# A change to a kernel

A Trainium2 kernel in Tile for eight cores. Each change is traced through the code before it is run; then its result is given, and at the end why.

## The inputs

From the reference program:

~~~python
kernel_name = 'mk_vit_tower_d1_tok_img1024_r4_a1b711'
~~~

The reference program's inputs, by name, type and shape, before any split over the cores:

~~~text
x: bfloat16 [16, 512, 256, 4]
L0_tok_weight: bfloat16 [256, 4]
L0_tok_weighted_sum: bfloat16 [256, 256]
L0_attn_wq: bfloat16 [256, 1024]
L0_attn_wk: bfloat16 [256, 1024]
L0_attn_wv: bfloat16 [256, 1024]
L0_attn_wo: bfloat16 [1024, 256]
L0_attn_proj: bfloat16 [64, 64]
L0_attn_w1: bfloat16 [256, 1024]
L0_attn_b1: bfloat16 [1024]
L0_attn_w2: bfloat16 [1024, 256]
L0_attn_b2: bfloat16 [256]
L0_attn_g1: bfloat16 [256]
L0_attn_beta1: bfloat16 [256]
L0_attn_g2: bfloat16 [256]
L0_attn_beta2: bfloat16 [256]
L0_ffn_gate_w: bfloat16 [9, 256]
L0_ffn_dyn_gate_w: bfloat16 [8, 128, 256]
L0_ffn_dyn_up_w: bfloat16 [8, 128, 256]
L0_ffn_dyn_down_w: bfloat16 [8, 256, 128]
L0_ffn_sh_gate_w: bfloat16 [1, 512, 256]
L0_ffn_sh_up_w: bfloat16 [1, 512, 256]
L0_ffn_sh_down_w: bfloat16 [1, 256, 512]
~~~

## The kernel

This version passes the check below.

~~~python
import concourse.bass as bass
from concourse import mybir
F32 = mybir.dt.float32
BF = mybir.dt.bfloat16
HF = mybir.dt.float16
ALU = mybir.AluOpType
ACT = mybir.ActivationFunctionType
AX = mybir.AxisListType
EPS = 1e-5
CAP = 1280.0
GROUPS = [list(range(8))]
def input_shard_spec():
    return {}
def kernel(tc, ins, outs):
    nc = tc.nc
    out = outs[0]
    V, S, G, T = nc.vector, nc.scalar, nc.gpsimd, nc.tensor
    pid_s = nc.sync.partition_id()
    pid_v = nc.vector.partition_id()
    def order(later, earlier):
        tc.add_manual_dep(
            later.ins,
            earlier.ins.name,
            mybir.DependencyInfo(mybir.DependencyClass.NoSync, mybir.DependencyReason.DATA),
            reason="psum bank order",
        )
    with (
        tc.sbuf_pool(name="const", bufs=1) as cp,
        tc.sbuf_pool(name="wts", bufs=1) as wp,
        tc.sbuf_pool(name="stage", bufs=1) as sp,
        tc.sbuf_pool(name="act", bufs=1) as ap,
        tc.sbuf_pool(name="tmp", bufs=3) as tp,
        tc.psum_pool(name="ps", bufs=6) as pp,
        tc.psum_pool(name="po", bufs=1) as pp2,
    ):
        def ps(shape, dt=F32):
            return pp.tile(shape, dt, name="ps", tag="ps")
        xT = {}
        def load_x(w, t):
            x_sb = ap.tile([128, 8, 128], BF, name=f"xT{w}_{t}", tag="xT", bufs=6)
            nc.sync.dma_start_transpose(
                out=x_sb[:],
                in_=ins["x"][bass.ds(pid_s + 8 * w, 1), t * 128 : (t + 1) * 128, :, :].rearrange(
                    "a p i d -> (a p) (i d)"
                ),
            )
            xT[w, t] = x_sb
        def load_w(nm, pat, shape, **kw):
            t = wp.tile(shape, BF, name=nm)
            nc.sync.dma_start(out=t[:], in_=ins[nm].rearrange(pat, **kw))
            return t
        ws_raw = sp.tile([128, 2, 256], BF, name="ws_raw")
        nc.scalar.dma_start(out=ws_raw[:], in_=ins["L0_tok_weighted_sum"].rearrange("(a p) i -> p a i", p=128))
        wt_raw = sp.tile([128, 2, 4], BF, name="wt_raw")
        nc.scalar.dma_start(out=wt_raw[:], in_=ins["L0_tok_weight"].rearrange("(a p) d -> p a d", p=128))
        for t in range(4):
            load_x(0, t)
        wTs = {}
        for d in "qk":
            wTs[d] = ap.tile([128, 8, 256], BF, name=f"wT{d}", tag="big", bufs=6)
            nc.sync.dma_start_transpose(out=wTs[d][:], in_=ins[f"L0_attn_w{d}"][:, :])
        vraw = sp.tile([16, 128], BF, name="vraw")
        ident = cp.tile([128, 128], BF, name="ident")
        identh = cp.tile([128, 128], HF, name="identh")
        maskT = cp.tile([128, 128], BF, name="maskT")
        ones = cp.tile([128, 128], BF, name="ones")
        V.memset(ident[:], 0.0)
        V.memset(ones[:], 1.0)
        G.affine_select(
            out=ident[:], in_=ident[:], compare_op=ALU.not_equal, fill=1.0, base=0,
            pattern=[[-1, 128]], channel_multiplier=1,
        )
        V.tensor_copy(out=identh[:], in_=ident[:])
        identf = cp.tile([128, 128], F32, name="identf")
        G.tensor_copy(out=identf[:], in_=ident[:])
        pj = cp.tile([128, 128], BF, name="pj")
        G.memset(pj[:], 0.0)
        for a in range(2):
            G.dma_start(out=pj[a * 64 : (a + 1) * 64, a * 64 : (a + 1) * 64], in_=ins["L0_attn_proj"][:, :])
        for k, nm in enumerate(["L0_attn_g1", "L0_attn_beta1", "L0_attn_g2", "L0_attn_beta2"]):
            G.dma_start(out=vraw[2 * k : 2 * k + 2, :], in_=ins[nm].rearrange("(a p) -> a p", p=128))
        G.dma_start(out=vraw[8:16, :], in_=ins["L0_attn_b1"].rearrange("(a p) -> a p", p=128))
        b2b = cp.tile([128, 256], BF, name="b2b")
        G.dma_start(out=b2b[:], in_=ins["L0_attn_b2"].rearrange("(a c) -> a c", a=1).broadcast_to([128, 256]))
        graw = sp.tile([9, 256], BF, name="graw")
        G.dma_start(out=graw[:], in_=ins["L0_ffn_gate_w"][:, :])
        G.affine_select(
            out=maskT[:], in_=ones[:], compare_op=ALU.is_ge, fill=0.0, base=0,
            pattern=[[1, 128]], channel_multiplier=-1,
        )
        tri4 = cp.tile([128, 4, 8], F32, name="tri4")
        V.memset(tri4[:], 1.0)
        G.affine_select(
            out=tri4[:], in_=tri4[:], compare_op=ALU.is_ge, fill=0.0, base=0,
            pattern=[[-1, 4], [1, 8]], channel_multiplier=0,
        )
        ltab = cp.tile([128, 8, 8], F32, name="ltab")
        V.memset(ltab[:], 1.0)
        G.affine_select(
            out=ltab[:], in_=ltab[:], compare_op=ALU.is_gt, fill=0.0, base=0,
            pattern=[[1, 8], [-1, 8]], channel_multiplier=0,
        )
        mhalf = cp.tile([128, 2], F32, name="mhalf")
        V.memset(mhalf[:], -0.5)
        wv = load_w("L0_attn_wv", "(a p) c -> p a c", [128, 2, 1024], p=128)
        load_x(1, 0)
        load_x(1, 1)
        def evac(i, dst, src):
            if i % 2 == 0:
                V.tensor_copy(out=dst, in_=src)
            else:
                S.copy(out=dst, in_=src)
        bc = lambda a, shape: a.broadcast_to(shape)
        wprod = ap.tile([128, 2, 256, 4], F32, name="wprod", tag="big", bufs=6)
        wlo = ap.tile([128, 2, 256, 4], BF, name="wlo", tag="big", bufs=6)
        wpr = ap.tile([128, 2, 256, 4], HF, name="wpr", tag="big", bufs=6)
        wtok = wp.tile([128, 8, 256], HF, name="wtok")
        wtlo = ap.tile([128, 8, 256], BF, name="wtlo", tag="ms", bufs=1)
        def prep_tok():
            def flip(ok, src, dst, idn, dt):
                p = ps([128, 8, 128], dt)
                for k in range(8):
                    T.transpose(p[:, k, :], src[:, ok, k * 32 : (k + 1) * 32, :].rearrange("p i d -> p (i d)"), idn)
                evac(1 - ok, dst[:, :, ok * 128 : (ok + 1) * 128], p[:])
            for ok in range(2):
                V.tensor_tensor(
                    out=wprod[:, ok], in0=ws_raw[:, ok].unsqueeze(2).broadcast_to([128, 256, 4]),
                    in1=wt_raw[:, ok].unsqueeze(1).broadcast_to([128, 256, 4]), op=ALU.mult,
                )
                S.copy(out=wpr[:, ok], in_=wprod[:, ok])
            for ok in range(2):
                flip(ok, wpr, wtok, identh[:], HF)
                V.tensor_tensor(out=wlo[:, ok], in0=wprod[:, ok], in1=wpr[:, ok], op=ALU.subtract)
            for ok in range(2):
                flip(ok, wlo, wtlo, ident[:], BF)
        vec = wp.tile([128, 16], F32, name="vec")
        def prep_vec():
            p = ps([128, 16], BF)
            T.transpose(p[:], vraw[:], ident[0:16, 0:16])
            V.tensor_copy(out=vec[:], in_=p[:])
        def ln_r(src, scales):
            st = tp.tile([128, 6], F32, name="st", bufs=4)
            mv = tp.tile([128, 2], F32, name="mv", bufs=8)
            V.bn_stats(out=st[:], in_=src)
            V.bn_aggr(out=mv[:], in_=st[:])
            n = len(scales)
            v = tp.tile([128, 2], F32, name="rpv", bufs=4)
            r = tp.tile([128, 2], F32, name="rpr", bufs=8)
            for i, (a, b) in enumerate(scales):
                V.tensor_scalar(out=v[:, i : i + 1], in0=mv[:, 1:2], scalar1=a, scalar2=b, op0=ALU.mult, op1=ALU.add)
            G.tensor_tensor(out=r[:, 0:n], in0=v[:, 0:n], in1=mhalf[:, 0:n], op=ALU.pow)
            return mv, r
        def normalise(eng, dst, src, mv, r):
            eng.tensor_scalar(
                out=dst, in0=src, scalar1=mv[:, 0:1], scalar2=r, op0=ALU.subtract, op1=ALU.mult
            )
        def transpose_half(dst, src, hf, g=None):
            p = ps([128, 2, 256], HF)
            for tt in range(2):
                for dk in range(2):
                    T.transpose(
                        p[:, dk, tt * 128 : (tt + 1) * 128],
                        src[:, hf * 2 + tt, dk * 128 : (dk + 1) * 128], identh[:],
                    )
            ds_ = slice(hf * 256, hf * 256 + 256)
            if g is None:
                evac(hf, dst[:, :, ds_], p[:])
            else:
                S.activation(
                    out=dst[:, 0, ds_], in_=p[:, 0], func=ACT.Identity, scale=vec[:, g : g + 1],
                    bias=vec[:, g + 2 : g + 3],
                )
                V.tensor_scalar(
                    out=dst[:, 1, ds_], in0=p[:, 1], scalar1=vec[:, g + 1 : g + 2],
                    scalar2=vec[:, g + 3 : g + 4], op0=ALU.mult, op1=ALU.add,
                )
        h_sb, xh, h1T = {}, {}, {}
        def tok_ln1(w):
            hs = ap.tile([128, 4, 256], F32, name=f"h{w}")
            xhat = ap.tile([128, 4, 256], F32, name=f"xh{w}")
            n1 = ap.tile([128, 4, 256], HF, name=f"n1{w}", tag="n", bufs=2)
            hT = ap.tile([128, 2, 512], HF, name=f"h1T{w}", tag="hT", bufs=3)
            h_sb[w], xh[w], h1T[w] = hs, xhat, hT
            mvr = {}
            def mm(t):
                ph = ps([128, 256])
                for k in range(16):
                    T.matmul(
                        ph[:], lhsT=xT[w, t][:, k % 8, :], rhs=(wtok if k < 8 else wtlo)[:, k % 8, :],
                        start=(k == 0), stop=(k == 15),
                    )
                S.copy(out=hs[:, t], in_=ph[:])
                mvr[t] = ln_r(hs[:, t], [(1.0 + EPS, EPS * EPS), (1.0, EPS)])
            def nm(t):
                mv, r = mvr[t]
                normalise(V, n1[:, t], hs[:, t], mv, r[:, 0:1])
                normalise(G, xhat[:, t], hs[:, t], mv, r[:, 1:2])
            return [
                lambda: mm(0), lambda: mm(1), lambda: nm(0), lambda: mm(2), lambda: nm(1), lambda: mm(3),
                lambda: transpose_half(hT, n1, 0, 0), lambda: nm(2), lambda: nm(3),
                lambda: transpose_half(hT, n1, 1, 0),
            ]
        wf = {d: wp.tile([128, 2, 1024], BF, name=f"wf{d}") for d in "qk"}
        def fold_qk():
            def mm(d, half):
                for dk in range(2):
                    pf = ps([128, 512])
                    for c in range(4):
                        T.matmul(
                            pf[:, c * 128 : (c + 1) * 128], lhsT=wTs[d][:, half * 4 + c, dk * 128 : (dk + 1) * 128],
                            rhs=pj[:], start=True, stop=True,
                        )
                    evac(dk, wf[d][:, dk, half * 512 : (half + 1) * 512], pf[:])
            return [lambda d=d, half=half: mm(d, half) for half in range(2) for d in "kq"]
        qT, kT, vv, kts = {}, {}, {}, {}
        def qkv(w):
            hT = h1T[w]
            for dst, store in (("k", kT), ("q", qT)):
                store[w] = ap.tile([128, 8, 512], BF, name=f"{dst}T{w}", tag="big", bufs=6)
            v = ap.tile([128, 4, 16, 65], BF, name=f"v{w}", tag="v", bufs=2)
            G.memset(v[:, :, :, 64:65], 1.0)
            vv[w] = v
            kt = ap.tile([128, 4, 8, 128], BF, name=f"kt{w}", tag="big", bufs=6)
            kts[w] = kt
            pend = {}
            seq = [(dst, c) for c in range(8) for dst in "kq"]
            def qk_a(n):
                dst, c = seq[n]
                p = ps([128, 512])
                for dk in range(2):
                    T.matmul(
                        p[:], lhsT=wf[dst][:, dk, c * 128 : (c + 1) * 128], rhs=hT[:, dk, :],
                        start=(dk == 0), stop=(dk == 1),
                    )
                x1 = tp.tile([128, 512], BF, name="x1", bufs=3)
                e = tp.tile([128, 512], BF, name="e", bufs=3)
                S.activation(out=x1[:], in_=p[:], func=ACT.Identity, bias=1.0)
                V.tensor_scalar(out=e[:], in0=x1[:], scalar1=-1.0, scalar2=0.0, op0=ALU.add, op1=ALU.min)
                pend[n] = x1, e
            def qk_b(n):
                dst, c = seq[n]
                x1, e = pend.pop(n)
                S.activation(out=e[:], in_=e[:], func=ACT.Exp)
                o = (kT if dst == "k" else qT)[w]
                V.tensor_tensor(out=o[:, c, :], in0=x1[:], in1=e[:], op=ALU.max)
                if dst == "k":
                    nc.sync.dma_start_transpose(out=kt[:, :, c, :], in_=o[:, c, :])
            def vm(t, half):
                p = ps([128, 8, 64])
                for dk in range(2):
                    T.matmul(
                        p[:], lhsT=hT[:, dk, t * 128 : (t + 1) * 128],
                        rhs=wv[:, dk, half * 512 : (half + 1) * 512], start=(dk == 0), stop=(dk == 1),
                    )
                evac(half, v[:, t, half * 8 : (half + 1) * 8, 0:64], p[:])
            ch = []
            for n in range(16):
                ch.append(lambda n=n: qk_a(n))
                if n % 2 == 1:
                    ch.append(lambda n=n: vm(n // 4, n // 2 % 2))
                if n:
                    ch.append(lambda n=n: qk_b(n - 1))
            ch.append(lambda: qk_b(15))
            return ch
        hx, h2T = {}, {}
        def attn(w):
            q, k, v = qT[w], kT[w], vv[w]
            xx, hxx = xh[w], h_sb[w]
            hT = ap.tile([128, 2, 512], HF, name=f"h2T{w}", tag="hT", bufs=3)
            n2 = ap.tile([128, 4, 256], HF, name=f"n2{w}", tag="n", bufs=2)
            hx[w], h2T[w] = hxx, hT
            ams, ats, atTs, st, mvr = {}, {}, {}, {}, {}
            kt = kts[w]
            cs = lambda j: slice(j * 128, (j + 1) * 128)
            def PA(j, hg):
                pas = [ps([128, 4, 128]) for _ in range(2)]
                for c in range(4):
                    for par in range(2):
                        rs = slice(par * 64, par * 64 + 64)
                        T.matmul(
                            pas[par][:, c, :], lhsT=k[rs, hg * 4 + c, cs(j)], rhs=q[rs, hg * 4 + c, cs(j)],
                            start=True, stop=True,
                        )
                am = [tp.tile([128, 4, 128], BF, name="am", bufs=6) for _ in range(2)]
                V.tensor_tensor(
                    out=am[0][:], in0=pas[0][:], in1=maskT[:].unsqueeze(1).broadcast_to([128, 4, 128]), op=ALU.mult
                )
                S.copy(out=am[1][:], in_=pas[1][:])
                G.affine_select(
                    out=am[1][:], in_=am[1][:], compare_op=ALU.is_ge, fill=0.0, base=0,
                    pattern=[[0, 4], [1, 128]], channel_multiplier=-1,
                )
                ams[j, hg] = am
            def PO(j, hg):
                if hg == 0:
                    ats[j] = tp.tile([128, 8, 2, 64], HF, name="at", bufs=2)
                po = pp2.tile([128, 2, 512], F32, name="po")
                am = ams[j, hg]
                first = [None, None]
                if j > 0:
                    for c in range(4):
                        for par in range(2):
                            rs = slice(par * 64, par * 64 + 64)
                            m = T.matmul(
                                po[:, par, c * 65 : (c + 1) * 65], lhsT=q[rs, hg * 4 + c, cs(j)],
                                rhs=st[hg][rs, c, :], start=(c == 0), stop=False, skip_group_check=True,
                            )
                            if c == 0:
                                first[par] = m
                            else:
                                order(m, first[par])
                for par in range(2):
                    for c in range(4):
                        m = T.matmul(
                            po[:, par, c * 65 : (c + 1) * 65], lhsT=am[par][:, c, :],
                            rhs=v[:, j, 2 * (hg * 4 + c) + par, :], start=(j == 0), stop=True,
                            skip_group_check=True,
                        )
                        if first[par] is not None:
                            order(m, first[par])
                pv = po[:, :, 0:260].rearrange("p b (c e) -> p b c e", e=65)
                rd = tp.tile([128, 2, 4], F32, name="rd", bufs=4)
                V.tensor_scalar(out=rd[:], in0=pv[:, :, :, 64], scalar1=1e-6, scalar2=None, op0=ALU.add)
                V.reciprocal(out=rd[:], in_=rd[:])
                V.tensor_tensor(
                    out=ats[j][:, hg * 4 : hg * 4 + 4].rearrange("p c b e -> p b c e"), in0=pv[:, :, :, 0:64],
                    in1=rd[:].unsqueeze(3).broadcast_to([128, 2, 4, 64]), op=ALU.mult,
                )
            def PSK(j, hg):
                pS = ps([128, 4, 65])
                for c in range(4):
                    for par in range(2):
                        T.matmul(
                            pS[par * 64 : par * 64 + 64, c, :],
                            lhsT=kt[:, j, hg * 4 + c, par * 64 : par * 64 + 64],
                            rhs=v[:, j, 2 * (hg * 4 + c) + par, :], start=True, stop=True,
                        )
                s_ = tp.tile([128, 4, 65], BF, name="st_", bufs=5)
                if j == 0:
                    S.copy(out=s_[:], in_=pS[:])
                else:
                    V.tensor_tensor(out=s_[:], in0=pS[:], in1=st[hg][:], op=ALU.add)
                st[hg] = s_
            def AT(j):
                atT = tp.tile([128, 8, 128], HF, name="atT", bufs=2)
                p = ps([128, 8, 128], HF)
                for c in range(8):
                    T.transpose(p[:, c, :], ats[j][:, c], identh[:])
                S.copy(out=atT[:], in_=p[:])
                atTs[j] = atT
            def WO(j):
                pw = ps([128, 256])
                for c in range(8):
                    T.matmul(pw[:], lhsT=atTs[j][:, c, :], rhs=wo[:, c, :], start=(c == 0), stop=(c == 7))
                V.tensor_tensor(out=xx[:, j], in0=pw[:], in1=xx[:, j], op=ALU.add)
                mvr[j] = ln_r(xx[:, j], [(1.0, EPS)])
            def WN(j):
                mv, r = mvr[j]
                normalise(V, n2[:, j], xx[:, j], mv, r[:, 0:1])
                G.tensor_tensor(out=hxx[:, j], in0=xx[:, j], in1=hxx[:, j], op=ALU.add)
                G.tensor_tensor(out=hxx[:, j], in0=hxx[:, j], in1=b2b[:], op=ALU.add)
            P = lambda f_, *a: (lambda: f_(*a))
            ch = [P(PA, 0, 0), P(PA, 0, 1)]
            us = [(j, hg) for j in range(4) for hg in range(2)]
            for i, (j, hg) in enumerate(us):
                if i + 2 < 8:
                    ch.append(P(PA, *us[i + 2]))
                ch.append(P(PO, j, hg))
                if hg == 0:
                    if j > 0:
                        ch.append(P(AT, j - 1))
                    if j > 1:
                        ch.append(P(WN, j - 2))
                if j < 3:
                    ch.append(P(PSK, j, hg))
                if hg == 1:
                    if j > 0:
                        ch.append(P(WO, j - 1))
                    if j == 3:
                        ch.append(P(transpose_half, hT, n2, 0, 4))
            ch += [P(AT, 3), P(WN, 2), P(WO, 3), P(WN, 3), P(transpose_half, hT, n2, 1, 4)]
            return ch
        ho, yT, yTf = {}, {}, {}
        def mlp(w):
            gT = ap.tile([128, 8, 512], HF, name=f"gT{w}", tag="big", bufs=6)
            o = hx[w]
            hT = ap.tile([128, 2, 512], HF, name=f"yT{w}", tag="hT", bufs=3)
            ho[w], yT[w] = o, hT
            mvr, ys = {}, {}
            def up(f):
                p = ps([128, 512])
                for dk in range(2):
                    T.matmul(
                        p[:], lhsT=w1[:, dk, f * 128 : (f + 1) * 128], rhs=h2T[w][:, dk, :],
                        start=(dk == 0), stop=(dk == 1),
                    )
                S.activation(out=gT[:, f], in_=p[:], func=ACT.Gelu, bias=vec[:, 8 + f : 9 + f])
            def down(t):
                p = ps([128, 256])
                for f in range(8):
                    T.matmul(
                        p[:], lhsT=gT[:, f, t * 128 : (t + 1) * 128], rhs=w2[:, f, :], start=(f == 0), stop=(f == 7)
                    )
                V.tensor_tensor(out=o[:, t], in0=p[:], in1=o[:, t], op=ALU.add)
                mvr[t] = ln_r(o[:, t], [(1.0, EPS)])
            def nm(t):
                mv, r = mvr[t]
                ys[t] = tp.tile([128, 256], F32, name="y", bufs=3)
                normalise(V, ys[t][:], o[:, t], mv, r[:, 0:1])
            def flip(hf):
                p = ps([128, 2, 256])
                for tt in range(2):
                    for dk in range(2):
                        T.transpose(
                            p[:, dk, tt * 128 : (tt + 1) * 128], ys[hf * 2 + tt][:, dk * 128 : (dk + 1) * 128],
                            identf[:],
                        )
                yf = tp.tile([128, 2, 256], F32, name="yf", bufs=2)
                V.tensor_copy(out=yf[:], in_=p[:])
                S.copy(out=hT[:, :, hf * 256 : hf * 256 + 256], in_=p[:])
                yTf[w, hf] = yf
            P = lambda f_, *a: (lambda: f_(*a))
            return [P(up, f) for f in range(8)], [
                P(down, 0), P(down, 1), P(nm, 0), P(down, 2), P(nm, 1), P(down, 3), P(flip, 0), P(nm, 2), P(nm, 3),
                P(flip, 1),
            ]
        fl, rw, mk, pos = {}, {}, {}, {}
        SH = [128, 4, 4, 8]
        F2 = [128, 128]
        allc = [ap.tile([128, 8, 8], F32, name=f"allc{w}") for w in range(2)]
        box = []
        def route(w):
            f = ap.tile([128, 4, 9], F32, name=f"fl{w}")
            fl[w] = f
            s = tp.tile([128, 4, 8], F32, name="srt", bufs=2)
            D = tp.tile(F2, F32, name="D", bufs=2)
            Fm = tp.tile(F2, F32, name="Fm", bufs=2)
            EX = tp.tile(F2, F32, name="EX", bufs=2)
            ab = tp.tile([128, 4, 8], F32, name="ab", bufs=2)
            den = tp.tile([128, 4, 4], F32, name="den", bufs=2)
            Z = tp.tile([128, 4], F32, name="Z", bufs=2)
            Z2 = tp.tile([128, 4], F32, name="Z2", bufs=2)
            c = tp.tile([128, 4, 4], F32, name="cc", bufs=2)
            a = tp.tile(F2, F32, name="ta", bufs=2)
            b = tp.tile(F2, F32, name="tb", bufs=2)
            r = ap.tile([128, 4, 8], F32, name=f"rw{w}")
            mkk = ap.tile([128, 4, 8], BF, name=f"mk{w}")
            pm = tp.tile([128, 5, 8], BF, name="pm", bufs=2)
            cnt = ap.tile([128, 8], F32, name=f"cnt{w}")
            po = ap.tile([128, 4, 8], F32, name=f"pos{w}")
            rw[w], mk[w], pos[w] = r, mkk, po
            v4 = lambda x: x[:].rearrange("p (t k j) -> p t k j", t=4, k=4)
            sj = bc(s[:].unsqueeze(2), SH)
            sk = bc(s[:, :, 0:4].unsqueeze(3), SH)
            pcs = []
            def r1(hf):
                p = ps([128, 2, 16])
                prev = None
                for tt in range(2):
                    for dk in range(2):
                        m = T.matmul(
                            p[:, tt, 0:9], lhsT=yTf[w, hf][:, dk, tt * 128 : (tt + 1) * 128], rhs=gwT[:, dk, 0:9],
                            start=(dk == 0), stop=(dk == 1),
                        )
                        if prev is not None:
                            order(m, prev)
                        prev = m
                V.tensor_copy(out=f[:, 2 * hf : 2 * hf + 2], in_=p[:, :, 0:9])
            def r1b():
                for t in range(4):
                    V.max(out=s[:, t, :], in_=f[:, t, 0:8])
            def r2():
                V.tensor_tensor(out=v4(D), in0=sj, in1=sk, op=ALU.subtract)
                V.scalar_tensor_tensor(out=ab[:], in0=s[:], scalar=-1.0, in1=s[:], op0=ALU.mult, op1=ALU.max)
            def r2b():
                V.tensor_tensor(
                    out=v4(Fm), in0=bc(ab[:].unsqueeze(2), SH), in1=bc(ab[:, :, 0:4].unsqueeze(3), SH), op=ALU.max
                )
            def r2c():
                V.scalar_tensor_tensor(out=Fm[:], in0=Fm[:], scalar=-0.2, in1=D[:], op0=ALU.mult, op1=ALU.is_le)
                V.tensor_scalar(out=D[:], in0=D[:], scalar1=0.0, scalar2=None, op0=ALU.min)
                S.activation(out=a[:], in_=D[:], func=ACT.Tanh, scale=0.5)
                V.tensor_tensor(out=v4(Fm), in0=v4(Fm), in1=bc(tri4[:].unsqueeze(1), SH), op=ALU.mult)
            def r2d():
                V.tensor_tensor(out=v4(D), in0=bc(f[:, :, 0:8].unsqueeze(2), SH), in1=sk, op=ALU.is_equal)
                V.tensor_scalar(out=b[:], in0=a[:], scalar1=-1.0, scalar2=1.0, op0=ALU.mult, op1=ALU.add)
            def r2e():
                V.reciprocal(out=b[:], in_=b[:])
            def r2f():
                V.scalar_tensor_tensor(out=EX[:], in0=a[:], scalar=1.0, in1=b[:], op0=ALU.add, op1=ALU.mult)
                V.memset(c[:, :, 0], 0.0)
                V.memset(c[:, :, 1], 1.0)
            def r3():
                V.tensor_tensor(out=Fm[:], in0=Fm[:], in1=EX[:], op=ALU.mult)
                V.reduce_sum(out=Z[:], in_=v4(EX)[:, :, 0, :], axis=AX.X)
                V.tensor_scalar(out=c[:, :, 2], in0=v4(EX)[:, :, 0, 1], scalar1=1.0, scalar2=None, op0=ALU.add)
            def r3b():
                V.reduce_sum(out=den[:], in_=v4(Fm), axis=AX.X)
                V.tensor_scalar(out=Z[:], in0=Z[:], scalar1=0.75, scalar2=None, op0=ALU.mult)
                V.tensor_tensor(out=c[:, :, 3], in0=c[:, :, 2], in1=v4(EX)[:, :, 0, 2], op=ALU.add)
            def r3c():
                V.reciprocal(out=den[:], in_=den[:])
                V.tensor_tensor(out=c[:], in0=c[:], in1=bc(Z[:].unsqueeze(2), [128, 4, 4]), op=ALU.is_lt)
            def r3d():
                V.tensor_tensor(out=c[:], in0=c[:], in1=den[:], op=ALU.mult)
            def r3e():
                V.tensor_tensor(out=v4(D), in0=v4(D), in1=bc(c[:].unsqueeze(3), SH), op=ALU.mult)
                V.reduce_sum(out=Z2[:], in_=c[:], axis=AX.X)
            def r3f():
                V.reduce_sum(out=r[:], in_=v4(D).rearrange("p t k e -> p t e k"), axis=AX.X)
                V.memset(pm[:, 0, :], 0.0)
                V.reciprocal(out=Z2[:], in_=Z2[:])
            def r3g():
                V.tensor_scalar(out=mkk[:], in0=r[:], scalar1=0.0, scalar2=None, op0=ALU.is_gt)
            def r4(t):
                V.tensor_tensor(out=pm[:, t + 1, :], in0=pm[:, t, :], in1=mkk[:, t, :], op=ALU.add)
            def r5():
                pn = ps([128, 5, 8])
                T.matmul(pn[:, 4, :], lhsT=ones[:], rhs=pm[:, 4, :], start=True, stop=True)
                V.tensor_copy(out=cnt[:], in_=pn[:, 4, :])
                cc = box[0]
                inc = cc.remote_dma_broadcast_einops(
                    allc[w][:], cnt[:], remote_sem=cc.sems[w], repeat="R p f -> S p R f"
                )
                cc.wait_inc(cc.sems[w], inc, acquire=[allc[w][:]])
            def r6():
                pc = ps([128, 4, 8])
                T.matmul(pc[:], lhsT=maskT[:], rhs=mkk[:], start=True, stop=False)
                T.matmul(pc[:], lhsT=ones[:], rhs=pm[:, 0:4, :], start=False, stop=True)
                V.tensor_tensor(out=r[:], in0=r[:], in1=bc(Z2[:].unsqueeze(2), [128, 4, 8]), op=ALU.mult)
                V.tensor_copy(out=po[:], in_=pc[:])
            return [
                lambda: r1(0), lambda: r1(1), r1b, r2, r2b, r2c, r2d, r2e, r2f, r3, r3b, r3c, r3d, r3e, r3f, r3g,
                lambda: r4(0), lambda: r4(1), lambda: r4(2), lambda: r4(3), r5, r6,
            ]
        def weights(w):
            f, r, mkk, po = fl[w], rw[w], mk[w], pos[w]
            t8 = tp.tile([128, 8, 8], F32, name="t8", bufs=2)
            base = tp.tile([128, 8], F32, name="base", bufs=2)
            mf = tp.tile([128, 4, 8], F32, name="mf", bufs=2)
            dm = tp.tile([128, 4, 9], F32, name="dm", bufs=2)
            mx = tp.tile([128, 4], F32, name="mx", bufs=2)
            sd = tp.tile([128, 4], F32, name="sd", bufs=2)
            sa = tp.tile([128, 4], F32, name="sa", bufs=2)
            a = tp.tile([128, 4, 9], F32, name="wa", bufs=2)
            b = tp.tile([128, 4, 9], F32, name="wb", bufs=2)
            w8 = ap.tile([128, 4], F32, name=f"w8{w}")
            wd = ap.tile([128, 4, 8], BF, name=f"wd{w}")
            w8s[w], wds[w] = w8, wd
            v = tp.tile([128, 2], F32, name="rpv", bufs=4)
            L = []
            A = L.append
            tt = lambda o, x, y, op: V.tensor_tensor(out=o, in0=x, in1=y, op=op)
            lrow = bc(ltab[:, bass.ds(pid_v, 1), :].rearrange("p a r -> p (a r)").unsqueeze(2), [128, 8, 8])
            A(lambda: tt(t8[:], allc[w][:], lrow, ALU.mult))
            if w == 1:
                A(lambda: tt(t8[:], t8[:], allc[0][:], ALU.add))
            A(lambda: V.reduce_sum(out=base[:], in_=t8[:].rearrange("p r e -> p e r"), axis=AX.X))
            A(lambda: tt(po[:], po[:], bc(base[:].unsqueeze(1), [128, 4, 8]), ALU.add))
            A(lambda: V.scalar_tensor_tensor(
                out=mf[:], in0=po[:], scalar=CAP, in1=mkk[:], op0=ALU.is_le, op1=ALU.mult))
            A(lambda: V.tensor_copy(out=dm[:, :, 8], in_=f[:, :, 8]))
            A(lambda: V.tensor_scalar(
                out=dm[:, :, 0:8], in0=mf[:], scalar1=-1.0, scalar2=1e30, op0=ALU.add, op1=ALU.mult))
            A(lambda: tt(dm[:, :, 0:8], dm[:, :, 0:8], f[:, :, 0:8], ALU.add))
            A(lambda: V.reduce_max(out=mx[:], in_=dm[:], axis=AX.X))
            A(lambda: tt(mf[:], mf[:], r[:], ALU.mult))
            A(lambda: tt(dm[:], dm[:], bc(mx[:].unsqueeze(2), [128, 4, 9]), ALU.subtract))
            A(lambda: S.activation(out=a[:], in_=dm[:], func=ACT.Tanh, scale=0.5))
            A(lambda: V.tensor_scalar(out=b[:], in0=a[:], scalar1=-1.0, scalar2=1.0, op0=ALU.mult, op1=ALU.add))
            A(lambda: V.reciprocal(out=b[:], in_=b[:]))
            A(lambda: V.scalar_tensor_tensor(out=dm[:], in0=a[:], scalar=1.0, in1=b[:], op0=ALU.add, op1=ALU.mult))
            A(lambda: V.reduce_sum(out=sd[:], in_=dm[:, :, 0:8], axis=AX.X))
            A(lambda: tt(sa[:], sd[:], dm[:, :, 8], ALU.add))
            A(lambda: V.reciprocal(out=sa[:], in_=sa[:]))
            A(lambda: tt(sd[:], sd[:], sa[:], ALU.mult))
            A(lambda: tt(wd[:], mf[:], bc(sd[:].unsqueeze(2), [128, 4, 8]), ALU.mult))
            A(lambda: tt(w8[:], dm[:, :, 8], sa[:], ALU.mult))
            return L
        w8s, wds, mds, sos = {}, {}, {}, {}
        def moe_up(w):
            md = ap.tile([128, 8, 512], BF, name=f"md{w}", tag="big", bufs=6)
            ms = ap.tile([128, 4, 512], BF, name=f"ms{w}", tag="ms", bufs=1)
            so = ap.tile([128, 4, 256], BF, name=f"so{w}", tag="so", bufs=1)
            mds[w], sos[w] = md, so
            pend = {}
            def up_a(f):
                pg, pu = ps([128, 512]), ps([128, 512])
                for pt, dyn, sh in ((pg, dgT, sgT), (pu, duT, suT)):
                    for dk in range(2):
                        lw = sh[:, dk, (f - 8) * 128 : (f - 7) * 128] if f >= 8 else dyn[:, dk, f, :]
                        T.matmul(pt[:], lhsT=lw, rhs=yT[w][:, dk, :], start=(dk == 0), stop=(dk == 1))
                sg = tp.tile([128, 512], BF, name="sg", bufs=3)
                S.activation(out=sg[:], in_=pg[:], func=ACT.Silu)
                pend[f] = pu, sg
            def up_b(f):
                pu, sg = pend.pop(f)
                V.tensor_tensor(out=(ms[:, f - 8] if f >= 8 else md[:, f]), in0=pu[:], in1=sg[:], op=ALU.mult)
            def sdown(t):
                p = ps([128, 256])
                for f in range(4):
                    T.matmul(
                        p[:], lhsT=ms[:, f, t * 128 : (t + 1) * 128], rhs=sdT[:, f, :], start=(f == 0), stop=(f == 3)
                    )
                S.copy(out=so[:, t], in_=p[:])
            fs = list(range(8, 12)) + list(range(8))
            ch = [lambda: up_a(8)]
            for i in range(1, 12):
                ch.append(lambda i=i: (up_a(fs[i]), up_b(fs[i - 1])))
            ch.append(lambda: up_b(7))
            return ch, [
                lambda t=t: sdown(t) for t in range(4)
            ]
        def moe_down(w, ob, direct=0):
            md = mds[w]
            pend = {}
            P = lambda f_, *a: (lambda: f_(*a))
            def wb_a(h, n):
                p = ps([128, 2, 2, 128])
                for a in range(2):
                    for t in range(2):
                        T.matmul(
                            p[:, a, t, :],
                            lhsT=wds[w][:, 2 * h + t, 2 * n + a : 2 * n + a + 1].broadcast_to([128, 128]),
                            rhs=ident[:], start=True, stop=True,
                        )
                src = p[:].rearrange("p a t k -> p a (t k)")
                if n % 2 >= direct:
                    wsb = tp.tile([128, 2, 256], BF, name="e", bufs=3)
                    S.copy(out=wsb[:], in_=src)
                    src = wsb[:]
                pend[h, n] = src
            def wb_b(h, n):
                m = md[:, 2 * n : 2 * n + 2, h * 256 : h * 256 + 256]
                V.tensor_tensor(out=m, in0=pend.pop((h, n)), in1=m, op=ALU.mult)
            def wbh(h):
                return [P(wb_a, h, 0)] + [
                    (lambda n=n: (wb_a(h, n), wb_b(h, n - 1))) for n in range(1, 4)
                ] + [P(wb_b, h, 3)]
            def pre(t):
                V.scalar_tensor_tensor(
                    out=ho[w][:, t], in0=sos[w][:, t], scalar=w8s[w][:, t : t + 1], in1=ho[w][:, t],
                    op0=ALU.mult, op1=ALU.add,
                )
            def down(t):
                p = ps([128, 256])
                for e in range(8):
                    T.matmul(
                        p[:], lhsT=md[:, e, t * 128 : (t + 1) * 128], rhs=ddT[:, e, :], start=(e == 0), stop=(e == 7)
                    )
                V.tensor_tensor(out=ob[:, t], in0=p[:], in1=ho[w][:, t], op=ALU.add)
            return wbh(0), wbh(1), [P(pre, t) for t in range(4)], [P(down, t) for t in range(4)]
        def send(cc, k, ev, src):
            inc = cc.remote_dma_broadcast_einops(ev, src, remote_sem=cc.sems[k], repeat="R p f -> S p R f")
            cc.wait_inc(cc.sems[k], inc, acquire=[ev])
        def store(w, t, ev):
            nc.sync.dma_start(
                out=out[w * 8 : (w + 1) * 8, t * 128 : (t + 1) * 128, :].rearrange("r p c -> p r c"), in_=ev
            )
        gwT = wp.tile([128, 2, 16], F32, name="gwT")
        dgT = wp.tile([128, 2, 8, 128], BF, name="dgT")
        duT = wp.tile([128, 2, 8, 128], BF, name="duT")
        ddT = wp.tile([128, 8, 256], BF, name="ddT")
        sgT = wp.tile([128, 2, 512], BF, name="sgT")
        suT = wp.tile([128, 2, 512], BF, name="suT")
        sdT = wp.tile([128, 4, 256], BF, name="sdT")
        def load_moe():
            fl_ = lambda nm: ins["L0_ffn_" + nm]
            tr = nc.sync.dma_start_transpose
            return [
                lambda: tr(out=sgT[:], in_=fl_("sh_gate_w").rearrange("a f h -> (a f) h")),
                lambda: tr(out=suT[:], in_=fl_("sh_up_w").rearrange("a f h -> (a f) h")),
                lambda: tr(
                    out=dgT[:].rearrange("p a e i -> p a (e i)"), in_=fl_("dyn_gate_w").rearrange("e i h -> (e i) h")
                ),
                lambda: tr(
                    out=duT[:].rearrange("p a e i -> p a (e i)"), in_=fl_("dyn_up_w").rearrange("e i h -> (e i) h")
                ),
                lambda: tr(out=sdT[:], in_=fl_("sh_down_w").rearrange("a h f -> (a h) f")),
                lambda: tr(
                    out=ddT[:].rearrange("p e h -> p (e h)").unsqueeze(1),
                    in_=fl_("dyn_down_w").rearrange("e h i -> (e h) i"),
                ),
            ]
        def prep_gate():
            p = ps([128, 2, 16], BF)
            for dk in range(2):
                T.transpose(p[:, dk, 0:9], graw[:, dk * 128 : (dk + 1) * 128], ident[0:9, 0:9])
            V.tensor_copy(out=gwT[:, :, 0:9], in_=p[:, :, 0:9])
        def emit(*streams):
            n = [len(s_) for s_ in streams]
            at_ = [0] * len(streams)
            for _ in range(sum(n)):
                i = min(
                    (k_ for k_ in range(len(n)) if at_[k_] < n[k_]), key=lambda k_: (at_[k_] + 0.5) / n[k_]
                )
                streams[i][at_[i]]()
                at_[i] += 1
        prep_tok()
        t0 = tok_ln1(0)
        t0[0]()
        prep_vec()
        emit(t0[1:], fold_qk())
        load_x(1, 2)
        load_x(1, 3)
        wo = load_w("L0_attn_wo", "(a p) c -> p a c", [128, 8, 256], p=128)
        prep_gate()
        ob = [ap.tile([128, 4, 256], BF, name=f"ob{w}") for w in range(2)]
        emit(qkv(0), tok_ln1(1))
        w1 = load_w("L0_attn_w1", "(a p) c -> p a c", [128, 2, 1024], p=128)
        w2 = load_w("L0_attn_w2", "(a p) c -> p a c", [128, 8, 256], p=128)
        emit(attn(0), qkv(1))
        for ld in load_moe():
            ld()
        mu0, md0 = mlp(0)
        a1 = attn(1)
        n = len(a1) - 10
        emit(a1[:n], mu0 + md0)
        up0, sd0 = moe_up(0)
        r0 = route(0)
        emit(a1[n:], up0[:6], r0[:6])
        V.tensor_scalar(
            out=allc[0][:, 0, 0:1], in0=h2T[1][:, 0, 511:512], scalar1=0.0, scalar2=None, op0=ALU.mult
        )
        with tc.collective(replica_groups=GROUPS, shared_outs=[allc[0][:], allc[1][:]], sems=2) as cc:
            box.append(cc)
            mu1, md1 = mlp(1)
            emit(mu1, r0[6:12])
            emit(md1, up0[6:9], r0[12:])
            r1 = route(1)
            up1, sd1 = moe_up(1)
            emit(up0[9:] + sd0 + up1[:5], r1, weights(0))
        wb0, wb0b, pre0, dn0 = moe_down(0, ob[0])
        evs = [ap.tile([128, 8, 512], BF, name=f"ev0{g}", tag="big", bufs=6) for g in range(2)]
        fin = [ap.tile([128, 4160], BF, name=f"ev1{g}", tag="v", bufs=2) for g in range(2)]
        fin = [
            fin[t // 2][:, (t % 2) * 2048 : (t % 2) * 2048 + 2048].rearrange("p (r c) -> p r c", c=256)
            for t in range(4)
        ]
        with tc.collective(replica_groups=GROUPS, shared_outs=[e[:] for e in evs] + fin, sems=6) as cc:
            def send0(g):
                send(cc, g, evs[g][:], ob[0][:, 2 * g : 2 * g + 2].rearrange("p a b -> p (a b)"))
                for tt in range(2):
                    store(0, 2 * g + tt, evs[g][:, :, tt * 256 : (tt + 1) * 256])
            g0 = [lambda: send0(0)]
            g1 = [lambda: send0(1)]
            w1_ = weights(1)
            emit(up1[5:8], wb0 + pre0[:2], w1_[:5])
            emit(up1[8:11], wb0b + pre0[2:] + dn0[:2] + g0, w1_[5:14])
            emit(up1[11:] + sd1, dn0[2:] + g1, w1_[14:])
            wb1, wb1b, pre1, dn1 = moe_down(1, ob[1], 1)
            def fin_t(t):
                dn1[t]()
                send(cc, 2 + t, fin[t], ob[1][:, t])
            emit(wb1)
            emit(pre1[:2], wb1b, [lambda: fin_t(0), lambda: fin_t(1)])
            emit(pre1[2:], [lambda: fin_t(2), lambda: fin_t(3)])
            for t in range(4):
                store(1, t, fin[t])
~~~

## The check

Each version is built for the chip and then run in the instruction-level simulator with its race detector on. The run must end, and the outputs must be finite and agree with the reference within bounds. A version can fail by a data race, a semaphore race, a deadlock, NaN or inf, wrong values, a read of memory that it has not written, or a refusal by the build. The simulator fills memory that was never written with NaN and refuses most reads of bytes that still belong to an earlier tile. Tile gives a tile its slot at its first write; tiles of one tag take their slots in the order in which the code first writes them, while other ready work may be reordered; a deadlock over slots is found when the kernel is built.

## Change 1, to the kernel above

~~~diff
--- before.py
+++ after.py
@@ -1,5 +1,6 @@
 import concourse.bass as bass
 from concourse import mybir
+from concourse.libnrt import PhysicalAddress, get_dma_mask_from_physical, logical_to_physical_core_id
 F32 = mybir.dt.float32
 BF = mybir.dt.bfloat16
 HF = mybir.dt.float16
@@ -650,12 +651,30 @@
                     )
                 V.tensor_tensor(out=ob[:, t], in0=p[:], in1=ho[w][:, t], op=ALU.add)
             return wbh(0), wbh(1), [P(pre, t) for t in range(4)], [P(down, t) for t in range(4)]
-        def send(cc, k, ev, src):
-            inc = cc.remote_dma_broadcast_einops(ev, src, remote_sem=cc.sems[k], repeat="R p f -> S p R f")
-            cc.wait_inc(cc.sems[k], inc, acquire=[ev])
-        def store(w, t, ev):
+        def send(cc, jobs):
+            for arm in tc.SwitchCoreId([mybir.EngineType.Pool], n=128):
+                rank = arm.logical % 8
+                if rank == 0:
+                    cc.wait_entry_barrier(synchronizes=[ev for _, ev, _ in jobs])
+                    for k, ev, _ in jobs:
+                        total = 0
+                        for r in range(1, 8):
+                            src = logical_to_physical_core_id(arm.logical + r, arm.node_id_4)
+                            total += bin(get_dma_mask_from_physical(src, arm.pa.phys)).count("1")
+                        cc.wait_inc(cc.sems[k], total, acquire=[ev])
+                else:
+                    dst = logical_to_physical_core_id(arm.logical - rank, arm.node_id_4)
+                    to = PhysicalAddress.from_phys(dst, node_id=arm.node_id_4)
+                    for k, ev, src in jobs:
+                        cc.remote_dma(
+                            ev[:, rank], src, remote_sem=cc.sems[k], pid=to.pnc, routing_id=to.rid,
+                            dma_engine_mask=get_dma_mask_from_physical(arm.pa.phys, dst),
+                        )
+        def store(w, t, ev, mine):
+            rows = slice(t * 128, (t + 1) * 128)
+            nc.sync.dma_start(out=out[w * 8, rows, :], in_=mine)
             nc.sync.dma_start(
-                out=out[w * 8 : (w + 1) * 8, t * 128 : (t + 1) * 128, :].rearrange("r p c -> p r c"), in_=ev
+                out=out[w * 8 + 1 : (w + 1) * 8, rows, :].rearrange("r p c -> p r c"), in_=ev[:, 1:8]
             )
         gwT = wp.tile([128, 2, 16], F32, name="gwT")
         dgT = wp.tile([128, 2, 8, 128], BF, name="dgT")
@@ -731,29 +750,26 @@
             up1, sd1 = moe_up(1)
             emit(up0[9:] + sd0 + up1[:5], r1, weights(0))
         wb0, wb0b, pre0, dn0 = moe_down(0, ob[0])
-        evs = [ap.tile([128, 8, 512], BF, name=f"ev0{g}", tag="big", bufs=6) for g in range(2)]
+        evs = [ap.tile([128, 2, 8, 256], BF, name=f"ev0{g}", tag="big", bufs=6) for g in range(2)]
         fin = [ap.tile([128, 4160], BF, name=f"ev1{g}", tag="v", bufs=2) for g in range(2)]
         fin = [
             fin[t // 2][:, (t % 2) * 2048 : (t % 2) * 2048 + 2048].rearrange("p (r c) -> p r c", c=256)
             for t in range(4)
         ]
-        with tc.collective(replica_groups=GROUPS, shared_outs=[e[:] for e in evs] + fin, sems=6) as cc:
-            def send0(g):
-                send(cc, g, evs[g][:], ob[0][:, 2 * g : 2 * g + 2].rearrange("p a b -> p (a b)"))
-                for tt in range(2):
-                    store(0, 2 * g + tt, evs[g][:, :, tt * 256 : (tt + 1) * 256])
-            g0 = [lambda: send0(0)]
-            g1 = [lambda: send0(1)]
+        evs = [evs[t // 2][:, t % 2] for t in range(4)]
+        with tc.collective(replica_groups=GROUPS, shared_outs=evs + fin, sems=8) as cc:
+            def send0():
+                send(cc, [(t, evs[t], ob[0][:, t]) for t in range(4)])
+                for t in range(4):
+                    store(0, t, evs[t], ob[0][:, t])
             w1_ = weights(1)
             emit(up1[5:8], wb0 + pre0[:2], w1_[:5])
-            emit(up1[8:11], wb0b + pre0[2:] + dn0[:2] + g0, w1_[5:14])
-            emit(up1[11:] + sd1, dn0[2:] + g1, w1_[14:])
+            emit(up1[8:11], wb0b + pre0[2:] + dn0[:2], w1_[5:14])
+            emit(up1[11:] + sd1, dn0[2:] + [send0], w1_[14:])
             wb1, wb1b, pre1, dn1 = moe_down(1, ob[1], 1)
-            def fin_t(t):
-                dn1[t]()
-                send(cc, 2 + t, fin[t], ob[1][:, t])
             emit(wb1)
-            emit(pre1[:2], wb1b, [lambda: fin_t(0), lambda: fin_t(1)])
-            emit(pre1[2:], [lambda: fin_t(2), lambda: fin_t(3)])
+            emit(pre1[:2], wb1b, dn1[:2])
+            emit(pre1[2:], dn1[2:])
+            send(cc, [(4 + t, fin[t], ob[1][:, t]) for t in range(4)])
             for t in range(4):
-                store(1, t, fin[t])
+                store(1, t, fin[t], ob[1][:, t])
~~~

### Trace

1. Hunks in order.
 - Import: adds `PhysicalAddress`, `get_dma_mask_from_physical`, `logical_to_physical_core_id`.
 - `send`: one broadcast per buffer becomes a per-core switch on Pool. Rank 0 takes an entry barrier and waits; ranks 1 to 7 each issue a remote DMA to rank 0. It touches `cc.sems[k]`, `ev` and `ob`.
 - `store`: the local row comes from `mine`, and rows 1 to 7 from `ev[:, 1:8]`.
 - `evs`: two `[128, 2, 8, 256]` tiles of tag `big`, viewed as four `[128, 8, 256]` pieces.
 - Collective: `sems` goes from 6 to 8, and `shared_outs` is now four `evs` views plus `fin`.
 - Sends: `send0` runs once after the last `dn0`. The four second-image sends come after all of `dn1`. The calls of `store` gain an argument.

2. Shapes. `ob[0][:, t]` is `[128, 256]` BF. `ev[:, rank]` of a `[128, 8, 256]` view is `[128, 256]`, the same 512 bytes per partition. For `fin[t]` the slice `(t % 2) * 2048` to `+ 2048`, rearranged with c=256, gives r=8, so `fin[t][:, rank]` is `[128, 256]` too. `out[w * 8, rows, :]` is `[128, 256]` against `mine`. `out[w * 8 + 1 : (w + 1) * 8, rows, :]` is 7 × 128 × 256, rearranged to `[128, 7, 256]` like `ev[:, 1:8]`. Partitions are dim 0 on the SBUF side throughout. The shapes agree.

3. Space and slots. The old `evs` tile was 8 × 512 × 2 = 8192 bytes per partition; the new one is 2 × 8 × 256 × 2 = 8192. Tag `big` keeps its slot size. `wprod` already fixes it at 2 × 256 × 4 × 4 = 8192. Nothing grows.

4. Slot order in `big`. The tiles before the two `evs` are the weight tiles, kT/qT/kt for each image, gT0, md0 and gT1; their order is unchanged. By `send0`, `md0` and `md1` are the late live ones, and the earlier tiles in the other slots (`gT`, `kT`, `qT`, `kt`) have finished readers. No waiting cycle over slots appears from the printed lines.

5. Which rank writes where? With `rank = arm.logical % 8`, rank 3 computes `arm.logical - 3` as the destination and writes `ev[:, 3]` at rank 0. Rank 1 writes row 1 and rank 7 writes row 7. No two senders share bytes, and row 0 is never sent; `store` takes that row from `mine`. On rank 0 every output row is covered: `out[0]` and `out[8]` from `ob`, rows 1 to 7 and 9 to 15 from `ev`. The image order matches `bass.ds(pid_s + 8 * w, 1)`.

6. Semaphore counts on rank 0. For job k, `total` sums the bits of `get_dma_mask_from_physical(src, arm.pa.phys)` over r = 1..7. Each sender passes `get_dma_mask_from_physical(arm.pa.phys, dst)`, with its own core first and rank 0 second, which is the same argument order. The wait equals the sum of the mask sizes, if each engine named in the mask adds one. The Trainium skill's DMA page says each participating engine posts a +1 to the semaphore; how the remote helper counts is not printed. Eight jobs use eight semaphores, k = 0..3 and 4..7, so no counter is shared and `sems=8` fits.

7. May a sender write before rank 0 has freed the slot? The only printed barrier is `cc.wait_entry_barrier(synchronizes=...)`, in the rank 0 arm. The sending arm goes directly to `cc.remote_dma`. Whether that call waits by itself for rank 0's ready signal lies in the library. If it does not, a fast rank could overwrite `v` or `big` bytes still in use at rank 0. The deciding lines are left out, so this stays a possibility and not a finding.

8. Deadlock? Rank 0 waits for seven senders. No sender waits for anything rank 0 does after its own wait, apart from the barrier. The second send comes after the first in every core's code. Nothing printed closes a cycle.

9. Source lifetime. `ob[0]` and `ob[1]` have their own tags with one tile each and are not rewritten after `down`. A sender that runs on after issuing its DMA spoils nothing in them. The `store` of `mine` is only a second reader.

10. What do ranks 1 to 7 hold in `ev`? The old `remote_dma_broadcast_einops` wrote every core's `ev`, and the `wait_inc` that followed ran on every core. Both are removed. Taking rank 5 through `send`: `rank == 0` is false, so it runs four `cc.remote_dma` calls, all into rank 0's memory. It executes no wait and no acquire on its own `ev`. No other core addresses rank 5 as a destination, since `dst` is always `arm.logical - rank`.

11. Who then reads `ev` on rank 5? `store(0, t, evs[t], ob[0][:, t])` stands outside the switch, so every core executes `in_=ev[:, 1:8]`. On rank 5 those bytes were never written under the name `evs[t]`. The slot is a reused `big` slot, whose last contents came from an earlier tile such as `kT`, `qT`, `kt` or `gT`. The same holds for `fin[t]`, whose `v` slot last held `v0` or `v1`. The old lines that covered this, a broadcast to all and a wait on all, have no successor in the seven other arms.

12. Could listing the tiles in `shared_outs` count as a write? It declares them as targets for peers, but no peer write reaches ranks 1 to 7. The `acquire=[ev]` argument sits in the rank 0 arm, so on the other ranks it is not executed. It may satisfy the build, which traces all arms, but not the memory at run time. The simulator refuses most reads of bytes that still belong to an earlier tile, and these DMA reads are of that kind.

13. If the read were let through, what would follow? Rank 5 would store its own image in `out[0]` and leftovers in rows 1 to 7. This is wrong unless only core 0's output is compared, which the printed lines do not say. The stale bytes are finite or an fp16/bf16 reinterpretation. An output comparison on every core would fail on values; one on core 0 alone would see correct data.

14. Weighing. Rank 0's path holds in shapes, rows and counts. The first certain defect is on ranks 1 to 7: the `store` of `evs[0]` reads SBUF that nothing wrote there for this tile, on every schedule. It precedes any output comparison. The unseen barrier inside `remote_dma` is a lesser possibility. The way to a pass is that ownership is handed over by the traced acquire and only core 0 is compared. The forecast is a refused read of another tile's leftover data.

Verdict before the run: it reads memory that it has not written, or goes out of bounds (chance of passing: 36 in 100).

### Result

The version read memory that it had not written, or went out of bounds.

~~~text
concourse.bass_interp.WorkerFailure: Worker process crashed during simulation: 5 (exit code 1), 7 (exit code 1), 8 (exit code 1)
Worker 5 raised RuntimeError: Attempt to read data for sbuf tensor ev00_2558 (id: 393) accessed memory that's potentially conflicting with
- gT0_1444 (line 386, id: 221)
(The other workers' errors are in this exception's `raised`, and on stderr.)
~~~

## Trying a fix

Step 11 found it: worker 5's refused read of ev00_2558, bytes still belonging to gT0_1444, is `store` reading `evs` outside the switch. The same slip affects `fin`. Both stores belong in the rank 0 arm, on Pool, where the announced counts order them after the peers' writes.

~~~diff
--- before.py
+++ after.py
@@ -652,5 +652,5 @@
                 V.tensor_tensor(out=ob[:, t], in0=p[:], in1=ho[w][:, t], op=ALU.add)
             return wbh(0), wbh(1), [P(pre, t) for t in range(4)], [P(down, t) for t in range(4)]
-        def send(cc, jobs):
+        def send(cc, w, jobs):
             for arm in tc.SwitchCoreId([mybir.EngineType.Pool], n=128):
                 rank = arm.logical % 8
@@ -663,4 +663,6 @@
                             total += bin(get_dma_mask_from_physical(src, arm.pa.phys)).count("1")
                         cc.wait_inc(cc.sems[k], total, acquire=[ev])
+                    for t in range(4):
+                        store(w, t, jobs[t][1], jobs[t][2])
                 else:
                     dst = logical_to_physical_core_id(arm.logical - rank, arm.node_id_4)
@@ -673,6 +675,6 @@
         def store(w, t, ev, mine):
             rows = slice(t * 128, (t + 1) * 128)
-            nc.sync.dma_start(out=out[w * 8, rows, :], in_=mine)
-            nc.sync.dma_start(
+            nc.gpsimd.dma_start(out=out[w * 8, rows, :], in_=mine)
+            nc.gpsimd.dma_start(
                 out=out[w * 8 + 1 : (w + 1) * 8, rows, :].rearrange("r p c -> p r c"), in_=ev[:, 1:8]
             )
@@ -760,7 +762,5 @@
         with tc.collective(replica_groups=GROUPS, shared_outs=evs + fin, sems=8) as cc:
             def send0():
-                send(cc, [(t, evs[t], ob[0][:, t]) for t in range(4)])
-                for t in range(4):
-                    store(0, t, evs[t], ob[0][:, t])
+                send(cc, 0, [(t, evs[t], ob[0][:, t]) for t in range(4)])
             w1_ = weights(1)
             emit(up1[5:8], wb0 + pre0[:2], w1_[:5])
@@ -771,5 +771,3 @@
             emit(pre1[:2], wb1b, dn1[:2])
             emit(pre1[2:], dn1[2:])
-            send(cc, [(4 + t, fin[t], ob[1][:, t]) for t in range(4)])
-            for t in range(4):
-                store(1, t, fin[t], ob[1][:, t])
+            send(cc, 1, [(4 + t, fin[t], ob[1][:, t]) for t in range(4)])
~~~

Ranks 1 to 7 no longer read `evs` or `fin`, and rank 0's stores from `ev[:, 1:8]` wait for the counts of their own arm. Space and counts stay unchanged. New risks are ordinary Pool DMAs inside the switch, Pool being held in the first arm until the peers send, and outputs left unwritten on ranks 1 to 7 if these are compared. The unseen mask counts and sender barrier may still hide a second fault. Chance of passing: 60 in 100.

The patched version passed the check.

The pass confirms that the seven other cores need not store for this check; the patched version was not run on a chip. The patch cures the fault, because those cores no longer read `evs` or `fin`. They also lose the store of their own image, so their `out` stays unwritten. Pool now issues the stores, and in the first arm these stores, not `wait_inc` itself, can hold it until the peers' data has landed. The forecast's doubts about the mask counts and the sender barrier rested on left-out lines.

## Why change 1 failed

The rule is the checker's: it refuses most reads of bytes that still belong to an earlier tile, here the `store`'s read of `ev`. In the kernel before the change, `remote_dma_broadcast_einops` filled all eight rows of `ev` on every core, so a `store` outside any switch was covered everywhere.

On a chip the leftover bytes would go to rows 1 to 7 of each image on the seven cores. The check does not compare those rows, so by these lines only the checker objects (not run).

The trace in hindsight. Steps 10 and 11 decided it: no core addresses the other seven, and `store` runs on all.

Step 10 is false at "the `wait_inc` that followed ran on every core": by default it executes nothing and makes later accesses of the acquired buffer wait. Its "executes no wait" also misses that the join pads the other arms up to the largest count, so in the failing version their later `store` waits too. Step 11 repeats the error in "a wait on all": of the two old lines, only the broadcast has no successor in the seven arms. Step 12's "not executed" is therefore no distinction between ranks.

The pass settles step 13's question: the patched version writes nothing to `out` on the seven cores, so their output is not what is compared. Step 7 rested on left-out lines; the patched version keeps that sender arm unchanged, and its pass settles nothing about the chip. Step 6's counting of masks was likewise left to an unseen helper; the pass bears the totals out in the simulator.

To carry over. When a broadcast to all cores becomes a gather to one, list every read of the landing buffer that all cores still execute, and find who writes those bytes on the cores that no longer receive.
